# Causal attention and gated feed-forward, with layer norms, over batch pairs

A Trainium2 kernel in raw Bass, and a series of changes to it. Each change is traced through the code, then its result is given.

The kernel handles two batches per pair and, while it computes attention for pair i, runs the feed-forward of pair i - 1 on the same engines. Each pair is 36 ticks of three parts, and every engine walks the same ticks and parts; `feed_forward_order` spreads the gate, up and down products over them. Matmul operands are split into high and low pieces by the scalar engine (`ACT.Copy`) and by a subtraction on the vector or gpsimd engine. Eight PSUM tensors of one bank each hold the gate, up, two down, score, turned-probability, value and turn results. Ordering between engines is by counting semaphores, most of whose targets are computed from the pair, tick and tile indices.

## The inputs

The reference program's inputs, by name, type and shape:

~~~text
x: float32 [16, 256, 512]
ctx_2048: float32 [16, 256, 512]
L0_ffn_w_gate: float32 [2048, 512]
L0_ffn_w_up: float32 [2048, 512]
L0_ffn_w_down: float32 [512, 2048]
~~~

## The kernel

This version passes the check below.

~~~python
from contextlib import ExitStack
import concourse.bass as bass
from concourse import mybir
F32 = mybir.dt.float32
F32R = mybir.dt.float32r
BF16 = mybir.dt.bfloat16
F16 = mybir.dt.float16
ALU = mybir.AluOpType
ACT = mybir.ActivationFunctionType
AX = mybir.AxisListType
P = 128
HEADS, HD = 16, 32
EPS = 1e-5
SCALE = HD ** -0.5
NEG = -3.0e38
P_SCALE = 2.0 ** 15
VP = HD + 1
T_PAIR = 4
H_PAIR = 2 * HEADS
FILLS = H_PAIR // 4
LAG_T, LAG_V = 1, 2
MM_TICK = 16
PARTS = ((0, 6), (6, 11), (11, 16))
STACK_INC = 16 * 12
USES = FILLS + T_PAIR
INPUT_NORM = {9: 1, 25: 2}
VALUES = {2: (0, 1), 12: (1, 0), 18: (1, 1), 28: (2, 0)}
Y_STATS = {(21, 2): 0, (33, 2): 1}
Y_NORM = {(33, 1): 0, (34, 1): 1, (34, 2): 2, (35, 1): 3}
Y_TURNED = {(34, 0): 0, (34, 1): 1, (35, 1): 2, (35, 2): 3}
Y_LO = {(34, 2): 0, (35, 0): 1, (35, 1): 2, (35, 2): 3}
def feed_forward_order(h_tiles, groups, kd):
    order = []
    per = h_tiles // groups
    for g in range(groups + 1):
        for i in range(per if g < groups else 0):
            j = g * per + i
            order += [("gate", j, 0, c) for c in range(3 * kd)]
            if i == 0 and g > 0:
                order += [("down", g - 1, t, c) for t in range(T_PAIR) for c in range(3 * per)]
            order += [("up", j, 0, c) for c in range(3 * kd)]
    order += [("down", groups - 1, t, c) for t in range(T_PAIR) for c in range(3 * per)]
    return order
def build(nc, x, ctx, gu_w, dn_w, out):
    batches, seq, dim = x.shape
    h_tiles = gu_w.shape[0]
    kd = dim // P
    groups = dn_w.shape[0]
    per = h_tiles // groups
    pairs = batches // 2
    assert seq == 2 * P and dim == HEADS * HD == 4 * P and batches % 2 == 0 and per == 2
    order = feed_forward_order(h_tiles, groups, kd)
    ticks = len(order) // MM_TICK
    assert ticks * MM_TICK == len(order) and ticks >= H_PAIR + LAG_V
    ends = {}
    for n, (kind, a, b, c) in enumerate(order):
        if c == (3 * kd if kind != "down" else 3 * per) - 1:
            part = next(i for i, (lo, hi) in enumerate(PARTS) if lo <= n % MM_TICK < hi)
            ends.setdefault((n // MM_TICK, part), []).append((kind, a, b))
    x_pair = x.rearrange("(i b) (t p) d -> i p (b t) d", b=2, p=P)
    out_pair = out.rearrange("(i b) (t p) d -> i p (b t) d", b=2, p=P)
    x_batch = x.rearrange("b (t p) d -> b p t d", p=P)
    ctx_batch = ctx.rearrange("b (t p) d -> b p t d", p=P)
    with ExitStack() as stack:
        def sb(name, shape, dt=F32):
            return stack.enter_context(nc.sbuf_tensor(name, shape, dt))
        def ps(name, shape=(P, 512), dt=F32):
            return stack.enter_context(nc.psum_tensor(name, list(shape), dt))
        def sem(name):
            return stack.enter_context(nc.semaphore(name))
        gu_hi = sb("gu_hi", [P, h_tiles, 2, kd, P], F32R)
        dn_hi = sb("dn_hi", [P, h_tiles, dim], F32R)
        gu_raw = sb("gu_raw", [P, 2, kd, P])
        dn_raw = sb("dn_raw", [P, per, dim])
        gu_lo = sb("gu_lo", [P, 2, 2, kd, P], F32R)
        dn_lo = sb("dn_lo", [P, per, dim], F32R)
        yt_hi = sb("yt_hi", [P, kd, T_PAIR * P], F32R)
        yt_lo = sb("yt_lo", [P, kd, T_PAIR * P], F32R)
        h_hi = sb("h_hi", [P, per, T_PAIR * P], F32R)
        h_lo = sb("h_lo", [P, per, T_PAIR * P], F32R)
        h_full = sb("h_full", [P, 2, T_PAIR * P])
        x_ffn = sb("x_ffn", [P, T_PAIR, dim])
        x_att = sb("x_att", [P, T_PAIR, dim])
        x_in = sb("x_in", [P, 2, dim])
        ctx_in = sb("ctx_in", [P, 2, dim])
        split = sb("split", [P, 4, 2 * P], F32R)
        stacks = sb("stacks", [P, 2, 4, 2, 2 * P], F32R)
        v_parts = sb("v_parts", [P, 2, HEADS, 3, VP], BF16)
        v_rest = sb("v_rest", [P, 2, HEADS // 2, HD])
        probs = sb("probs", [P, 2, 3 * P])
        pt_hi = sb("pt_hi", [P, 2, 3 * P], F16)
        pt_lo = sb("pt_lo", [P, 2, 3 * P], F16)
        heads_out = sb("heads_out", [P, 2, 4, VP])
        quotient = sb("quotient", [P, 2, 4])
        y_in = sb("y_in", [P, dim])
        neg_max = sb("neg_max", [P, 2, 2])
        in_stats, y_stats = sb("in_stats", [P, 2, 6]), sb("y_stats", [P, 2, 6])
        in_moments, y_moments = sb("in_moments", [P, 2, 2]), sb("y_moments", [P, T_PAIR, 2])
        in_var, y_var = sb("in_var", [P, 2]), sb("y_var", [P, T_PAIR])
        in_rstd, y_rstd = sb("in_rstd", [P, 2]), sb("y_rstd", [P, T_PAIR])
        minus_half = sb("minus_half", [P, 2])
        mask = sb("mask", [P, 2 * P])
        ident = sb("ident", [P, P])
        gate_ps, up_ps = ps("gate_ps"), ps("up_ps")
        down_ps = [ps("down_ps0"), ps("down_ps1")]
        score_ps, pt_ps, pv_ps, turn_ps = ps("score_ps"), ps("pt_ps"), ps("pv_ps"), ps("turn_ps")
        x_in_loaded, ctx_loaded, x_att_loaded = sem("x_in_loaded"), sem("ctx_loaded"), sem("x_att_loaded")
        x_ffn_loaded, out_stored = sem("x_ffn_loaded"), sem("out_stored")
        gu_loaded, dn_loaded = sem("gu_loaded"), sem("dn_loaded")
        stack_loaded = [sem("stack_loaded0"), sem("stack_loaded1")]
        scores_done, pt_done, pv_done, turned = sem("scores_done"), sem("pt_done"), sem("pv_done"), sem("turned")
        gate_done, up_done, down_done = sem("gate_done"), sem("up_done"), sem("down_done")
        masked, pt_lo_done, pv_reduced = sem("masked"), sem("pt_lo_done"), sem("pv_reduced")
        quotient_done, heads_scaled, x_att_added = sem("quotient_done"), sem("heads_scaled"), sem("x_att_added")
        in_stats_done, in_moments_done, in_var_done, in_normed = (
            sem("in_stats_done"), sem("in_moments_done"), sem("in_var_done"), sem("in_normed"))
        y_stats_done, y_moments_done, y_var_done, y_normed = (
            sem("y_stats_done"), sem("y_moments_done"), sem("y_var_done"), sem("y_normed"))
        turn_lo_done = sem("turn_lo_done")
        gate_free, up_free, down_free = sem("gate_free"), sem("up_free"), sem("down_free")
        exp_done, pt_hi_done, turn_hi_done = sem("exp_done"), sem("pt_hi_done"), sem("turn_hi_done")
        tanh_done, h_hi_done = sem("tanh_done"), sem("h_hi_done")
        v1_done, v2_done, gu_hi_done, dn_hi_done = sem("v1_done"), sem("v2_done"), sem("gu_hi_done"), sem("dn_hi_done")
        zeroed, consts_ready = sem("zeroed"), sem("consts_ready")
        in_rstd_done, y_rstd_done = sem("in_rstd_done"), sem("y_rstd_done")
        v_rest_done, v_ready = sem("v_rest_done"), sem("v_ready")
        h_lo_done, gu_lo_done, dn_lo_done = sem("h_lo_done"), sem("gu_lo_done"), sem("dn_lo_done")
        sp_passed, dve_passed = sem("sp_passed"), sem("dve_passed")
        block = stack.enter_context(nc.Block())
        def starts(i, k=0):
            return isinstance(i, int) and i == 0 and k == 0
        def row(array, i):
            if isinstance(i, int):
                return array[i]
            names = "abcd"[:len(array.shape) - 1]
            return array[bass.ds(i, 1)].rearrange(f"z {' '.join(names)} -> (z a) {' '.join(names[1:])}")
        def fill_at(t, more):
            return t // 4 + 1 if t % 4 == 0 and t < (H_PAIR if more else H_PAIR - 4) else None
        def fill_use(i, g):
            return USES * i + g
        def y_use(i, tile, more):
            return USES * i + (FILLS + 1 if more else FILLS) + tile
        def gates_ended(t, part):
            before = (t, part - 1) if part else (t - 1, 2)
            return [a for kind, a, _ in ends.get(before, []) if kind == "gate"]
        @block.sync
        def _(sp):
            def load_batch(i, b):
                n = 2 * i + b
                if not starts(i, b):
                    sp.wait_ge(turned, USES * i + 4 * b)
                    sp.sem_inc(sp_passed, 1)
                    sp.wait_ge(v_ready, 2 * n)
                    sp.sem_inc(sp_passed, 1)
                sp.dma_start(x_in[:], row(x_batch, n)).then_inc(x_in_loaded, 16)
                sp.dma_start(ctx_in[:], row(ctx_batch, n)).then_inc(ctx_loaded, 16)
            def fill_stack(i, g):
                sp.wait_ge(turn_lo_done, fill_use(i, g) + 1)
                sp.sem_inc(sp_passed, 1)
                if not (isinstance(i, int) and FILLS * i + g < 2):
                    sp.wait_ge(scores_done, H_PAIR * i + 4 * (g - 1))
                for r, parts in enumerate((slice(0, 3, 2), slice(0, 4, 3), slice(1, 3, 1))):
                    for j in range(4):
                        sp.dma_start(stacks[HD * r:HD * r + HD, g % 2, j, :, :].bitcast(F32),
                                     split[HD * j:HD * j + HD, parts, :].bitcast(F32)).then_inc(stack_loaded[g % 2], 16)
            def load_gu(j):
                sp.dma_start(gu_raw[:], gu_w[j]).then_inc(gu_loaded, 16)
            def load_dn(k):
                sp.dma_start(dn_raw[:], dn_w[k]).then_inc(dn_loaded, 16)
            def hand_over(i):
                sp.wait_ge(y_normed, T_PAIR * i)
                sp.dma_start(x_ffn[:], x_att[:]).then_inc(x_ffn_loaded, 16)
            def load_pair(i):
                if not starts(i):
                    sp.wait_ge(x_ffn_loaded, 16 * i)
                    sp.sem_inc(sp_passed, 1)
                sp.dma_start(x_att[:], row(x_pair, i)).then_inc(x_att_loaded, 16)
            def attention(i, t, more):
                if fill_at(t, more) is not None:
                    fill_stack(i, fill_at(t, more))
                if t == 8:
                    load_batch(i, 1)
                if t == 24 and more:
                    load_batch(i, 2)
            def feed_forward(i, t, last):
                for part in range(3):
                    for kind, a, b in ends.get((t, part), []):
                        if kind == "up" and not (last and a + 3 >= h_tiles):
                            sp.wait_ge(gu_lo_done, h_tiles * (i - 1) + a + 3)
                            load_gu((a + 3) % h_tiles)
                        if kind == "down" and b == T_PAIR - 1 and not (last and a + 2 >= groups):
                            sp.wait_ge(dn_lo_done, groups * (i - 1) + a + 2)
                            load_dn((a + 2) % groups)
            def store(i):
                for tile in range(T_PAIR):
                    sp.wait_ge(down_free, 2 + groups * T_PAIR * i - T_PAIR + tile + 1)
                    sp.sem_inc(sp_passed, 1)
                    sp.dma_start(row(out_pair, i - 1)[:, tile, :], x_ffn[:, tile, :]).then_inc(out_stored, 16)
                sp.wait_ge(out_stored, 16 * T_PAIR * i)
                sp.sem_inc(sp_passed, 1)
            load_batch(0, 0)
            load_gu(0)
            load_dn(0)
            load_pair(0)
            fill_stack(0, 0)
            for t in range(ticks):
                attention(0, t, True)
                if t + 1 < h_tiles + 3:
                    if t + 1 <= h_tiles:
                        sp.wait_ge(gu_hi_done, t + 1)
                    else:
                        sp.wait_ge(gu_lo_done, t + 1 - h_tiles)
                    load_gu((t + 1) % h_tiles)
                if t % 2 == 1 and t // 2 + 1 < groups + 2:
                    if t // 2 + 1 <= groups:
                        sp.wait_ge(dn_hi_done, t // 2 + 1)
                    else:
                        sp.wait_ge(dn_lo_done, t // 2 + 1 - groups)
                    load_dn((t // 2 + 1) % groups)
            def pair(i, more):
                hand_over(i)
                load_pair(i)
                for t in range(ticks):
                    attention(i, t, more)
                    feed_forward(i, t, False)
                store(i)
            with sp.Fori(1, pairs - 1) as i:
                pair(i, True)
            pair(pairs - 1, False)
            hand_over(pairs)
            for t in range(ticks):
                feed_forward(pairs, t, True)
            store(pairs)
        @block.tensor
        def _(pe):
            def turn_qk(i, g):
                if g % 4 == 0:
                    pe.wait_ge(in_normed, 2 * (2 * i + g // 4) + 2)
                    pe.wait_ge(ctx_loaded, 16 * (2 * i + g // 4) + 16)
                if not starts(i, g):
                    pe.wait_ge(turn_lo_done, fill_use(i, g))
                c = (g % 4) * P
                for n, source in enumerate((x_in, ctx_in)):
                    for tile in range(2):
                        mm = pe.transpose(turn_ps[:, (2 * n + tile) * P:(2 * n + tile + 1) * P],
                                          source[:, tile, c:c + P], ident[:])
                mm.then_inc(turned, 1)
            def scores(i, t):
                if t % 4 == 0:
                    pe.wait_ge(stack_loaded[t // 4 % 2], STACK_INC * (FILLS // 2 * i + t // 8 + 1))
                if not starts(i, t):
                    pe.wait_ge(masked, 2 * (H_PAIR * i + t))
                s = stacks[0:3 * HD, t // 4 % 2, t % 4]
                for tile in range(2):
                    mm = pe.matmul(score_ps[:, tile * 2 * P:(tile + 1) * 2 * P],
                                   s[:, 0, tile * P:(tile + 1) * P], s[:, 1, :], start=True, stop=True)
                mm.then_inc(scores_done, 1)
            def turn_probs(i, t):
                pe.wait_ge(exp_done, 2 * (H_PAIR * i + t) + 2)
                if not starts(i, t):
                    pe.wait_ge(pt_lo_done, H_PAIR * i + t)
                for n in range(3):
                    mm = pe.transpose(pt_ps[:, n * P:(n + 1) * P], probs[:, t % 2, n * P:(n + 1) * P], ident[:])
                mm.then_inc(pt_done, 1)
            def values(i, t):
                if t % 8 == 0:
                    pe.wait_ge(v_ready, 4 * i + t // 8 + 1)
                pe.wait_ge(pt_lo_done, H_PAIR * i + t + 1)
                if not starts(i, t):
                    pe.wait_ge(pv_reduced, H_PAIR * i + t)
                for tile, blocks in enumerate((((0, 0),), ((1, 0), (2, 1)))):
                    for n, (b, keys) in enumerate(blocks):
                        for part in (pt_hi, pt_lo):
                            mm = pe.matmul(pv_ps[:, tile * 3 * VP:(tile + 1) * 3 * VP],
                                           part[:, t % 2, b * P:(b + 1) * P],
                                           v_parts[:, keys, t % HEADS].rearrange("p a v -> p (a v)"),
                                           start=(n == 0 and part is pt_hi),
                                           stop=(n == len(blocks) - 1 and part is pt_lo))
                mm.then_inc(pv_done, 1)
            def turn_y(i, tile, more):
                pe.wait_ge(y_normed, T_PAIR * i + tile + 1)
                if tile != 1:
                    pe.wait_ge(turn_lo_done, y_use(i, tile, more) - (1 if tile else 0))
                for k in range(kd):
                    mm = pe.transpose((turn_ps, score_ps)[tile % 2][:, k * P:(k + 1) * P],
                                      y_in[:, k * P:(k + 1) * P], ident[:])
                mm.then_inc(turned, 1)
            def product(i, n):
                kind, a, b, c = order[n]
                if kind == "down":
                    hh, term = divmod(c, 3)
                    if c == 0:
                        pe.wait_ge(down_free, groups * T_PAIR * (i - 1) + a * T_PAIR + b + 1)
                    if b == 0 and c == 0:
                        pe.wait_ge(dn_lo_done, groups * (i - 1) + a + 1)
                    if b == 0 and term == 0:
                        pe.wait_ge(h_lo_done, 2 + h_tiles * (i - 1) + per * a + hh + 1)
                    mm = pe.matmul(down_ps[b % 2][:], (h_lo if term == 1 else h_hi)[:, hh, b * P:(b + 1) * P],
                                   dn_lo[:, hh] if term == 2 else dn_hi[:, per * a + hh],
                                   start=(c == 0), stop=(c == 3 * per - 1))
                    if c == 3 * per - 1:
                        mm.then_inc(down_done, 1)
                    return
                u = 0 if kind == "gate" else 1
                k, term = divmod(c, 3)
                if c == 0:
                    pe.wait_ge((gate_free, up_free)[u], h_tiles * (i - 1) + a + 1)
                if c == 0 and u == 0:
                    pe.wait_ge(gu_lo_done, h_tiles * (i - 1) + a + 1)
                mm = pe.matmul((gate_ps, up_ps)[u][:],
                               gu_lo[:, a % 2, u, k] if term == 2 else gu_hi[:, a, u, k],
                               (yt_lo if term == 1 else yt_hi)[:, k, :], start=(c == 0), stop=(c == 3 * kd - 1))
                if c == 3 * kd - 1:
                    mm.then_inc((gate_done, up_done)[u], 1)
            def pair(i, attend=True, feed=True, more=True):
                if feed:
                    pe.wait_ge(turn_lo_done, USES * i + (1 if attend else 0))
                for t in range(ticks):
                    for part, (lo, hi) in enumerate(PARTS):
                        if attend and part == 0 and t < H_PAIR:
                            scores(i, t)
                        if attend and part == 0 and fill_at(t, more) is not None:
                            turn_qk(i, fill_at(t, more))
                        if attend and part == 1 and 0 <= t - LAG_T < H_PAIR:
                            turn_probs(i, t - LAG_T)
                        if attend and part == 2 and 0 <= t - LAG_V < H_PAIR:
                            values(i, t - LAG_V)
                        if attend and (t, part) in Y_TURNED:
                            turn_y(i, Y_TURNED[t, part], more)
                        if feed:
                            for n in range(MM_TICK * t + lo, MM_TICK * t + hi):
                                product(i, n)
            pe.wait_ge(consts_ready, 3)
            turn_qk(0, 0)
            pair(0, feed=False)
            pe.wait_ge(gu_hi_done, h_tiles)
            pe.wait_ge(dn_hi_done, groups)
            with pe.Fori(1, pairs - 1) as i:
                pair(i)
            pair(pairs - 1, more=False)
            pair(pairs, attend=False)
        @block.vector
        def _(dve):
            def input_norm(i, b):
                n = 2 * i + b
                dve.wait_ge(x_in_loaded, 16 * n + 16)
                for tile in range(2):
                    dve.bn_stats(in_stats[:, tile, :], x_in[:, tile, :]).then_inc(in_stats_done, 1)
                dve.wait_ge(in_stats_done, 2 * n + 2)
                dve.sem_inc(dve_passed, 1)
                for tile in range(2):
                    dve.bn_aggr(in_moments[:, tile, :], in_stats[:, tile, :]).then_inc(in_moments_done, 1)
                dve.wait_ge(in_moments_done, 2 * n + 2)
                dve.tensor_scalar(in_var[:], in_moments[:, :, 1], EPS, None, ALU.add).then_inc(in_var_done, 1)
                dve.wait_ge(in_rstd_done, n + 1)
                for tile in range(2):
                    dve.tensor_scalar(x_in[:, tile, :], x_in[:, tile, :], in_moments[:, tile, 0:1],
                                      in_rstd[:, tile:tile + 1], ALU.subtract, ALU.mult).then_inc(in_normed, 1)
            def y_stats_of(i, half):
                dve.wait_ge(x_att_added, FILLS * i + 4 * half + 4)
                for tile in range(2):
                    dve.bn_stats(y_stats[:, tile, :], x_att[:, 2 * half + tile, :]).then_inc(y_stats_done, 1)
                dve.wait_ge(y_stats_done, 4 * i + 2 * half + 2)
                dve.sem_inc(dve_passed, 1)
                for tile in range(2):
                    dve.bn_aggr(y_moments[:, 2 * half + tile, :], y_stats[:, tile, :]).then_inc(y_moments_done, 1)
                dve.wait_ge(y_moments_done, 4 * i + 2 * half + 2)
                dve.tensor_scalar(y_var[:, 2 * half:2 * half + 2], y_moments[:, 2 * half:2 * half + 2, 1], EPS, None, ALU.add).then_inc(y_var_done, 1)
            def y_norm(i, tile, more):
                if tile % 2 == 0:
                    dve.wait_ge(y_rstd_done, 2 * i + tile // 2 + 1)
                if tile:
                    dve.wait_ge(turned, y_use(i, tile, more))
                dve.tensor_scalar(y_in[:], x_att[:, tile, :], y_moments[:, tile, 0:1],
                                  y_rstd[:, tile:tile + 1], ALU.subtract, ALU.mult).then_inc(y_normed, 1)
            def mask_scores(i, t):
                dve.wait_ge(scores_done, H_PAIR * i + t + 1)
                if not (isinstance(i, int) and H_PAIR * i + t < 2):
                    dve.wait_ge(pt_done, H_PAIR * i + t - 1)
                dve.sem_inc(dve_passed, 1)
                for tile, (lo, hi, m) in enumerate(((0, P, P), (P, 3 * P, 0))):
                    dve.tensor_tensor_reduce(probs[:, t % 2, lo:hi], score_ps[:, tile * 2 * P:tile * 2 * P + hi - lo],
                                             mask[:, m:], -SCALE, -NEG, ALU.add, ALU.min,
                                             neg_max[:, t % 2, tile:tile + 1]).then_inc(masked, 1)
            def split_qk_lo(i, g):
                use = fill_use(i, g)
                dve.wait_ge(turn_hi_done, use + 1)
                dve.tensor_tensor(split[:, 1:4:2, :], turn_ps[:].rearrange("p (a n) -> p a n", a=2),
                                  split[:, 0:4:2, :].bitcast(F32), ALU.subtract).then_inc(turn_lo_done, 1)
            def split_y_lo(i, tile, more):
                dve.wait_ge(turn_hi_done, y_use(i, tile, more) + 1)
                cols = slice(tile * P, (tile + 1) * P)
                dve.tensor_tensor(yt_lo[:, :, cols], (turn_ps, score_ps)[tile % 2][:].rearrange("p (k n) -> p k n", k=kd),
                                  yt_hi[:, :, cols].bitcast(F32), ALU.subtract).then_inc(turn_lo_done, 1)
            def split_probs_lo(i, t):
                dve.wait_ge(pt_hi_done, H_PAIR * i + t + 1)
                dve.scalar_tensor_tensor(out=pt_lo[:, t % 2, :], in0=pt_ps[:, 0:3 * P], scalar=P_SCALE,
                                         in1=pt_hi[:, t % 2, :], op0=ALU.mult, op1=ALU.subtract
                                         ).then_inc(pt_lo_done, 1)
            def collect_head(i, t):
                dve.wait_ge(pv_done, H_PAIR * i + t + 1)
                if t % 4 == 0 and not starts(i, t):
                    dve.wait_ge(x_att_added, FILLS * i + t // 4)
                dve.tensor_reduce(heads_out[:, :, t % 4, :],
                                  pv_ps[:, 0:6 * VP].rearrange("p (q a v) -> p q v a", q=2, a=3),
                                  AX.X, ALU.add).then_inc(pv_reduced, 1)
                if t % 4 < 3:
                    return
                g = t // 4
                dve.wait_ge(pv_reduced, H_PAIR * i + t + 1)
                dve.reciprocal(quotient[:], heads_out[:, :, :, HD]).then_inc(quotient_done, 1)
                dve.wait_ge(quotient_done, FILLS * i + g + 1)
                dve.tensor_tensor(heads_out[:, :, :, 0:HD], heads_out[:, :, :, 0:HD],
                                  quotient[:].unsqueeze(3).broadcast_to([P, 2, 4, HD]), ALU.mult
                                  ).then_inc(heads_scaled, 1)
                if g == 0:
                    dve.wait_ge(x_att_loaded, 16 * i + 16)
                dve.wait_ge(heads_scaled, FILLS * i + g + 1)
                xs = x_att[:, 2 * (g // 4):2 * (g // 4) + 2, (g % 4) * P:(g % 4 + 1) * P].rearrange(
                    "p q (h d) -> p q h d", h=4)
                dve.tensor_tensor(xs, xs, heads_out[:, :, :, 0:HD], ALU.add).then_inc(x_att_added, 1)
            def gated(i, j):
                n = h_tiles * (i - 1) + j
                dve.wait_ge(tanh_done, n + 1)
                hf = h_full[:, j % 2, :]
                dve.scalar_tensor_tensor(out=hf, in0=hf, scalar=1.0, in1=gate_ps[:], op0=ALU.add, op1=ALU.mult
                                         ).then_inc(gate_free, 1)
            def hidden(i, j):
                n = h_tiles * (i - 1) + j
                dve.wait_ge(up_done, n + 1)
                dve.wait_ge(gate_free, n + 2)
                hf = h_full[:, j % 2, :]
                dve.scalar_tensor_tensor(out=hf, in0=hf, scalar=0.5, in1=up_ps[:], op0=ALU.mult, op1=ALU.mult
                                         ).then_inc(up_free, 1)
            def add_down(i, k, tile):
                n = groups * T_PAIR * (i - 1) + T_PAIR * k + tile
                dve.wait_ge(down_done, n + 1)
                if k == 0 and tile == 0:
                    dve.wait_ge(x_ffn_loaded, 16 * i)
                if k:
                    dve.wait_ge(down_free, 2 + n - T_PAIR + 1)
                dve.tensor_tensor(x_ffn[:, tile, :], x_ffn[:, tile, :], down_ps[tile % 2][:], ALU.add
                                  ).then_inc(down_free, 1)
            def pair(i, attend=True, feed=True, more=True):
                for t in range(ticks):
                    for part in range(3):
                        if attend and part == 0 and t < H_PAIR:
                            mask_scores(i, t)
                        if attend and part == 1 and fill_at(t, more) is not None:
                            split_qk_lo(i, fill_at(t, more))
                        if attend and part == 1 and 0 <= t - LAG_T < H_PAIR:
                            split_probs_lo(i, t - LAG_T)
                        if attend and part == 2 and 0 <= t - LAG_V < H_PAIR:
                            collect_head(i, t - LAG_V)
                        if attend and part == 2 and t in INPUT_NORM and (more or INPUT_NORM[t] == 1):
                            input_norm(i, INPUT_NORM[t])
                        if attend and (t, part) in Y_STATS:
                            y_stats_of(i, Y_STATS[t, part])
                        if attend and (t, part) in Y_NORM:
                            y_norm(i, Y_NORM[t, part], more)
                        if feed:
                            for j in gates_ended(t, part):
                                gated(i, j)
                            for kind, a, b in ends.get((t, part), []):
                                if kind == "up":
                                    hidden(i, a)
                                if kind == "down":
                                    add_down(i, a, b)
                        if attend and (t, part) in Y_LO:
                            split_y_lo(i, Y_LO[t, part], more)
            dve.sem_inc(gate_free, 1)
            dve.sem_inc(up_free, 1)
            dve.sem_inc(down_free, 2)
            dve.wait_ge(consts_ready, 3)
            input_norm(0, 0)
            split_qk_lo(0, 0)
            pair(0, feed=False)
            with dve.Fori(1, pairs - 1) as i:
                pair(i)
            pair(pairs - 1, more=False)
            pair(pairs, attend=False)
        @block.scalar
        def _(act):
            def exponentials(i, t):
                for tile, (lo, hi) in enumerate(((0, P), (P, 3 * P))):
                    act.wait_ge(masked, 2 * (H_PAIR * i + t) + tile + 1)
                    p = probs[:, t % 2, lo:hi]
                    act.activation(p, p, ACT.Exp, bias=neg_max[:, t % 2, tile:tile + 1], scale=-1.0
                                   ).then_inc(exp_done, 1)
            def split_qk_hi(i, g):
                act.wait_ge(turned, fill_use(i, g) + 1)
                if not starts(i, g):
                    act.wait_ge(stack_loaded[(g - 1) % 2], STACK_INC * (FILLS // 2 * i + (g - 1) // 2 + 1))
                act.activation(split[:, 0:4:2, :], turn_ps[:].rearrange("p (a n) -> p a n", a=2), ACT.Copy
                               ).then_inc(turn_hi_done, 1)
            def split_y_hi(i, tile, more):
                act.wait_ge(turned, y_use(i, tile, more) + 1)
                if tile == 0 and not starts(i):
                    act.wait_ge(up_done, h_tiles * i)
                act.activation(yt_hi[:, :, tile * P:(tile + 1) * P],
                               (turn_ps, score_ps)[tile % 2][:].rearrange("p (k n) -> p k n", k=kd), ACT.Copy
                               ).then_inc(turn_hi_done, 1)
            def split_probs_hi(i, t):
                act.wait_ge(pt_done, H_PAIR * i + t + 1)
                if not (isinstance(i, int) and H_PAIR * i + t < 2):
                    act.wait_ge(pv_done, H_PAIR * i + t - 1)
                act.activation(pt_hi[:, t % 2, :], pt_ps[:, 0:3 * P], ACT.Copy, scale=P_SCALE
                               ).then_inc(pt_hi_done, 1)
            def values_first(i, b, half):
                n = 2 * i + b
                act.wait_ge(ctx_loaded, 16 * n + 16)
                if not starts(i, b):
                    act.wait_ge(pv_done, HEADS * n - HEADS // 2 + 8 * half)
                h = slice(8 * half, 8 * half + 8)
                act.activation(v_parts[:, :, h, 0, 0:HD],
                               ctx_in[:].rearrange("p t (h d) -> p t h d", h=HEADS)[:, :, h, :], ACT.Copy
                               ).then_inc(v1_done, 1)
            def values_second(i, b, half):
                act.wait_ge(v_rest_done, 2 * (2 * i + b) + half + 1)
                act.activation(v_parts[:, :, 8 * half:8 * half + 8, 1, 0:HD], v_rest[:], ACT.Copy
                               ).then_inc(v2_done, 1)
            def tanh(i, j):
                n = h_tiles * (i - 1) + j
                act.wait_ge(gate_done, n + 1)
                act.wait_ge(h_lo_done, n + 1)
                act.activation(h_full[:, j % 2, :], gate_ps[:], ACT.Tanh, scale=0.5).then_inc(tanh_done, 1)
            def split_h_hi(i, j):
                act.wait_ge(up_free, h_tiles * (i - 1) + j + 2)
                act.activation(h_hi[:, j % per, :], h_full[:, j % 2, :], ACT.Copy).then_inc(h_hi_done, 1)
            def weights_hi(t):
                if t < h_tiles:
                    act.wait_ge(gu_loaded, 16 * t + 16)
                    act.activation(gu_hi[:, t], gu_raw[:], ACT.Copy).then_inc(gu_hi_done, 1)
                if t % 2 == 0 and t // 2 < groups:
                    act.wait_ge(dn_loaded, 16 * (t // 2) + 16)
                    act.activation(dn_hi[:, t // 2 * per:(t // 2 + 1) * per], dn_raw[:], ACT.Copy
                                   ).then_inc(dn_hi_done, 1)
            def pair(i, attend=True, feed=True, more=True, load=False):
                for t in range(ticks):
                    for part in range(3):
                        if attend and part == 0 and t < H_PAIR:
                            exponentials(i, t)
                        if attend and part == 0 and fill_at(t, more) is not None:
                            split_qk_hi(i, fill_at(t, more))
                        if attend and part == 1 and 0 <= t - LAG_T < H_PAIR:
                            split_probs_hi(i, t - LAG_T)
                        if attend and part == 1 and t in VALUES and (more or VALUES[t][0] < 2):
                            values_first(i, *VALUES[t])
                        if attend and part == 2 and t in VALUES and (more or VALUES[t][0] < 2):
                            values_second(i, *VALUES[t])
                        if feed:
                            for kind, a, b in ends.get((t, part), []):
                                if kind == "gate":
                                    tanh(i, a)
                                if kind == "up":
                                    split_h_hi(i, a)
                        if attend and (t, part) in Y_LO:
                            split_y_hi(i, Y_LO[t, part], more)
                        if load and part == 2:
                            weights_hi(t)
            act.wait_ge(consts_ready, 3)
            values_first(0, 0, 0)
            split_qk_hi(0, 0)
            values_second(0, 0, 0)
            pair(0, feed=False, load=True)
            with act.Fori(1, pairs - 1) as i:
                pair(i)
            pair(pairs - 1, more=False)
            pair(pairs, attend=False)
        @block.gpsimd
        def _(pool):
            def input_rstd(i, b):
                pool.wait_ge(in_var_done, 2 * i + b + 1)
                pool.tensor_tensor(in_rstd[:], in_var[:], minus_half[:], ALU.pow).then_inc(in_rstd_done, 1)
            def y_rstd_of(i, half):
                pool.wait_ge(y_var_done, 2 * i + half + 1)
                pool.tensor_tensor(y_rstd[:, 2 * half:2 * half + 2], y_var[:, 2 * half:2 * half + 2], minus_half[:], ALU.pow).then_inc(y_rstd_done, 1)
            def values_rest(i, b, half):
                h = slice(8 * half, 8 * half + 8)
                pool.wait_ge(v1_done, 2 * (2 * i + b) + half + 1)
                if not starts(i, 2 * b + half):
                    pool.wait_ge(v_ready, 2 * (2 * i + b) + half)
                pool.tensor_tensor(v_rest[:], ctx_in[:].rearrange("p t (h d) -> p t h d", h=HEADS)[:, :, h, :],
                                   v_parts[:, :, h, 0, 0:HD], ALU.subtract).then_inc(v_rest_done, 1)
            def values_third(i, b, half):
                pool.wait_ge(v2_done, 2 * (2 * i + b) + half + 1)
                h = slice(8 * half, 8 * half + 8)
                pool.tensor_tensor(v_parts[:, :, h, 2, 0:HD], v_rest[:], v_parts[:, :, h, 1, 0:HD],
                                   ALU.subtract).then_inc(v_ready, 1)
            def split_h_lo(i, j):
                pool.wait_ge(h_hi_done, h_tiles * (i - 1) + j + 1)
                pool.tensor_tensor(h_lo[:, j % per, :], h_full[:, j % 2, :], h_hi[:, j % per, :].bitcast(F32),
                                   ALU.subtract).then_inc(h_lo_done, 1)
            def weights_gu_lo(n, j):
                pool.wait_ge(gu_loaded, 16 * (h_tiles + n + 1))
                pool.tensor_tensor(gu_lo[:, j % 2].rearrange("p u k n -> p (u k n)"),
                                   gu_raw[:].rearrange("p u k n -> p (u k n)"),
                                   gu_hi[:, j].bitcast(F32).rearrange("p u k n -> p (u k n)"), ALU.subtract
                                   ).then_inc(gu_lo_done, 1)
            def weights_dn_lo(n, k):
                pool.wait_ge(dn_loaded, 16 * (groups + n + 1))
                pool.tensor_tensor(dn_lo[:], dn_raw[:], dn_hi[:, per * k:per * (k + 1)].bitcast(F32), ALU.subtract
                                   ).then_inc(dn_lo_done, 1)
            def pair(i, attend=True, feed=True, more=True, load=False):
                for t in range(ticks):
                    for part in range(3):
                        if attend and part == 1 and t in VALUES and (more or VALUES[t][0] < 2):
                            values_rest(i, *VALUES[t])
                        if attend and part == 2 and t in VALUES and (more or VALUES[t][0] < 2):
                            values_third(i, *VALUES[t])
                        if attend and part == 2 and t in INPUT_NORM and (more or INPUT_NORM[t] == 1):
                            input_rstd(i, INPUT_NORM[t])
                        if attend and (t, part) in Y_STATS:
                            y_rstd_of(i, Y_STATS[t, part])
                        if feed:
                            for kind, a, b in ends.get((t, part), []):
                                if kind == "up":
                                    split_h_lo(i, a)
                                    if i is not pairs or a + 2 < h_tiles:
                                        pool.wait_ge(up_done, h_tiles * (i - 1) + a + 1)
                                        weights_gu_lo(h_tiles * (i - 1) + a + 2, (a + 2) % h_tiles)
                                if kind == "down" and b == T_PAIR - 1 and (i is not pairs or a + 1 < groups):
                                    pool.wait_ge(down_done, T_PAIR * (groups * (i - 1) + a + 1))
                                    weights_dn_lo(groups * (i - 1) + a + 1, (a + 1) % groups)
                        if load and part == 2 and h_tiles <= t < h_tiles + 2:
                            pool.wait_ge(gu_hi_done, t - h_tiles + 1)
                            weights_gu_lo(t - h_tiles, t - h_tiles)
                        if load and part == 2 and t == h_tiles + 2:
                            pool.wait_ge(dn_hi_done, 1)
                            weights_dn_lo(0, 0)
            pool.sem_inc(h_lo_done, 2)
            pool.memset(minus_half[:], -0.5)
            pool.memset(ident[:], 0.0).then_inc(zeroed, 1)
            pool.memset(mask[:], 0.0).then_inc(zeroed, 1)
            pool.memset(v_parts[:].rearrange("p t h a v -> p (t h a v)"), 0.0).then_inc(zeroed, 1)
            pool.wait_ge(zeroed, 3)
            pool.affine_select(out=ident[:], in_=ident[:], compare_op=ALU.not_equal, fill=1.0, base=0,
                               pattern=[[-1, P]], channel_multiplier=1).then_inc(consts_ready, 1)
            pool.affine_select(out=mask[:, P:], in_=mask[:, P:], compare_op=ALU.is_ge, fill=NEG, base=0,
                               pattern=[[-1, P]], channel_multiplier=1).then_inc(consts_ready, 1)
            pool.memset(v_parts[:, :, :, 0, HD], 1.0).then_inc(consts_ready, 1)
            values_rest(0, 0, 0)
            input_rstd(0, 0)
            values_third(0, 0, 0)
            pair(0, feed=False, load=True)
            with pool.Fori(1, pairs - 1) as i:
                pair(i)
            pair(pairs - 1, more=False)
            pair(pairs, attend=False)
def kernel(x, ctx_2048, L0_ffn_w_gate, L0_ffn_w_up, L0_ffn_w_down):
    import numpy as np
    import concourse.bacc as bacc
    from concourse.bass_utils import run_bass_kernel_spmd
    x, ctx = np.ascontiguousarray(x), np.ascontiguousarray(ctx_2048)
    hidden, dim = L0_ffn_w_gate.shape
    h_tiles, kd = hidden // P, dim // P
    gu = np.stack([np.asarray(w).reshape(h_tiles, P, kd, P) for w in (L0_ffn_w_gate, L0_ffn_w_up)])
    gu = np.ascontiguousarray(gu.transpose(1, 4, 0, 3, 2))
    dn = np.ascontiguousarray(np.asarray(L0_ffn_w_down).reshape(dim, h_tiles // 2, 2, P).transpose(1, 3, 2, 0))
    nc = bacc.Bacc("TRN2", target_bir_lowering=False, num_devices=1)
    arrays = {"x_dram": x, "ctx_dram": ctx, "gu_dram": gu, "dn_dram": dn}
    args = [nc.dram_tensor(n, a.shape, mybir.dt.from_np(a.dtype), kind="ExternalInput").ap()
            for n, a in arrays.items()]
    out = nc.dram_tensor("out_dram", x.shape, F32, kind="ExternalOutput").ap()
    build(nc, *args, out)
    r = run_bass_kernel_spmd(nc, [arrays], core_ids=[0])
    return r.results[0]["out_dram"]
~~~

## The check

Each version is built for the chip and then run in the instruction-level simulator with its race detector on. The run must end, and the outputs must be finite and agree with the reference within bounds. A version can fail by a data race (a PSUM bank conflict among them), a semaphore race, a deadlock, NaN or inf, wrong values, a read of memory that it has not written, or a refusal by the build. The simulator fills memory that was never written with NaN and refuses most reads of bytes that still belong to an earlier tile.

## Change 1, to the kernel above

This one passes the check and is taken as given; a later change starts from it.

~~~diff
--- before.py
+++ after.py
@@ -478,7 +478,7 @@
             with dve.Fori(1, pairs - 1) as i:
                 pair(i)
             pair(pairs - 1, more=False)
-            pair(pairs, attend=False)
+            pair(pairs, attend=False, more=False)
         @block.scalar
         def _(act):
             def exponentials(i, t):
@@ -566,7 +566,7 @@
             with act.Fori(1, pairs - 1) as i:
                 pair(i)
             pair(pairs - 1, more=False)
-            pair(pairs, attend=False)
+            pair(pairs, attend=False, more=False)
         @block.gpsimd
         def _(pool):
             def input_rstd(i, b):
~~~

## Change 2, to the kernel above

~~~diff
--- before.py
+++ after.py
@@ -23,8 +23,9 @@
 PARTS = ((0, 6), (6, 11), (11, 16))
 STACK_INC = 16 * 12
 USES = FILLS + T_PAIR
-INPUT_NORM = {9: 1, 25: 2}
+INPUT_NORM = {10: 1, 26: 2}
 VALUES = {2: (0, 1), 12: (1, 0), 18: (1, 1), 28: (2, 0)}
+PIECES_READ = 13
 Y_STATS = {(21, 2): 0, (33, 2): 1}
 Y_NORM = {(33, 1): 0, (34, 1): 1, (34, 2): 2, (35, 1): 3}
 Y_TURNED = {(34, 0): 0, (34, 1): 1, (35, 1): 2, (35, 2): 3}
~~~

The change moves the two `INPUT_NORM` entries one tick later, to 10 and 26, and adds an unused constant `PIECES_READ`. Two things are to be checked: whether `in_normed` reaches the counts `turn_qk` awaits at ticks 12 and 28 without a circular wait, and whether `input_norm` and `input_rstd` meet through `in_var_done` and `in_rstd_done` with each engine's earlier work able to finish.

`turn_qk(i, 4)` at tick 12 awaits `in_normed` 4i + 4, and `turn_qk(i, 8)` at tick 28 awaits 4i + 6. `input_norm(i, 1)` and `input_norm(i, 2)` each add two, now in part 2 of ticks 10 and 26, reaching just those counts. Before its `input_norm` the vector engine needs tensor steps of tick 10 or 26 and earlier, such as `values` behind `collect_head`. The tensor engine issues all of these before the turns of ticks 12 and 28, so no circle forms.

`input_norm(i, 1)` first awaits the load the sync engine issues at tick 8, behind `turned` 12i + 4, `v_ready` 4i + 2 and `fill_stack(i, 3)`, whose low split the vector engine made at `(8, 1)`. Batch 2's load is issued at tick 24, behind `turned` 12i + 8 and `v_ready` 4i + 4 from tick 18. Both engines read the same `INPUT_NORM`, and both place the step before that part's feed-forward work. What gpsimd must finish first lies in earlier parts, which the vector engine has passed, so `in_var_done` n + 1 is answered by `in_rstd_done` n + 1.

Verdict: it passes the check.

Result: the version passed the check.

## Change 3, to the kernel above

~~~diff
--- before.py
+++ after.py
@@ -456,8 +456,6 @@
                             input_norm(i, INPUT_NORM[t])
                         if attend and (t, part) in Y_STATS:
                             y_stats_of(i, Y_STATS[t, part])
-                        if attend and (t, part) in Y_NORM:
-                            y_norm(i, Y_NORM[t, part], more)
                         if feed:
                             for j in gates_ended(t, part):
                                 gated(i, j)
@@ -468,6 +466,8 @@
                                     add_down(i, a, b)
                         if attend and (t, part) in Y_LO:
                             split_y_lo(i, Y_LO[t, part], more)
+                        if attend and (t, part) in Y_NORM:
+                            y_norm(i, Y_NORM[t, part], more)
             dve.sem_inc(gate_free, 1)
             dve.sem_inc(up_free, 1)
             dve.sem_inc(down_free, 2)
@@ -478,7 +478,7 @@
             with dve.Fori(1, pairs - 1) as i:
                 pair(i)
             pair(pairs - 1, more=False)
-            pair(pairs, attend=False)
+            pair(pairs, attend=False, more=False)
         @block.scalar
         def _(act):
             def exponentials(i, t):
~~~

The change moves the vector engine's `y_norm` behind the feed-forward steps and `split_y_lo` of the same part, and passes `more=False` to its closing pair. Two things are to be checked: whether `split_y_lo` gets its `turn_hi_done` count without the `y_norm` now behind it, and whether the `up_done` and `down_done` awaited before `y_norm` come from products the tensor engine issues without needing that `y_normed`.

Parts `(34, 2)` and `(35, 1)` hold both a `split_y_lo` and a `y_norm`. At `(34, 2)` tile 0's split needs `split_y_hi`, which needs `turn_y` of `(34, 0)`, which needs the `y_norm` of `(33, 1)`. At `(35, 1)` tile 2's split leads back to the `y_norm` of `(34, 2)`. Each split depends on a `y_norm` of an earlier part, so the first place holds.

The schedule ends at `(35, 2)`: 36 ticks, 576 products, 16 hidden tiles. The last down group takes products 552 to 575, so up 15 takes 540 to 551. Part `(34, 1)` starts at product 550, so up 15 ends there. In that part the vector engine now runs `hidden(i, 15)`, which awaits `up_done` 16i, before `y_norm(i, 1, more)`. The tensor engine runs `turn_y(i, 1, more)`, which awaits `y_normed` 4i + 2, before its products. `y_normed` stands at 4i + 1, products 550 and 551 wait behind it, and `up_done` stays one short. Pair 0 has `feed=False`, so the circle closes in pair 1.

Verdict: it deadlocks.

Result: the version deadlocked.

~~~text
DeadlockException: Deadlock detected!
simulate(): machine quiescent with 19 timeline(s) still parked — deadlock:
  Core 0: DVE waits for PE, PE waits for DVE.
  The program has branches, so an instruction said to be still to come may never run.
  Core 0: DVE is stuck at I-6277 (RegisterAlu, just before kernel.py:433): up_done (Sem114) is 15 and must be >= 16. PE I-1506 (Matmult, kernel.py:310) adds 1 on each pass of its loop, and PE is stuck in that loop at I-3023; 47 more instructions would add to it.
  Cor
~~~

## Change 4, to the kernel above

~~~diff
--- before.py
+++ after.py
@@ -30,16 +30,19 @@
 Y_TURNED = {(34, 0): 0, (34, 1): 1, (35, 1): 2, (35, 2): 3}
 Y_LO = {(34, 2): 0, (35, 0): 1, (35, 1): 2, (35, 2): 3}
 def feed_forward_order(h_tiles, groups, kd):
+    per, steps = h_tiles // groups, 3 * kd
+    piece = steps // T_PAIR
+    def down(g, tile):
+        return [("down", g, tile, c) for c in range(3 * per)]
     order = []
-    per = h_tiles // groups
-    for g in range(groups + 1):
-        for i in range(per if g < groups else 0):
-            j = g * per + i
-            order += [("gate", j, 0, c) for c in range(3 * kd)]
-            if i == 0 and g > 0:
-                order += [("down", g - 1, t, c) for t in range(T_PAIR) for c in range(3 * per)]
-            order += [("up", j, 0, c) for c in range(3 * kd)]
-    order += [("down", groups - 1, t, c) for t in range(T_PAIR) for c in range(3 * per)]
+    for j in range(h_tiles):
+        order += [("gate", j, 0, c) for c in range(steps)]
+        for tile in range(T_PAIR):
+            if j % per == 0 and j > 0:
+                order += down(j // per - 1, tile)
+            order += [("up", j, 0, c) for c in range(piece * tile, piece * (tile + 1))]
+    for tile in range(T_PAIR):
+        order += down(groups - 1, tile)
     return order
 def build(nc, x, ctx, gu_w, dn_w, out):
     batches, seq, dim = x.shape
@@ -107,6 +110,7 @@
         x_in_loaded, ctx_loaded, x_att_loaded = sem("x_in_loaded"), sem("ctx_loaded"), sem("x_att_loaded")
         x_ffn_loaded, out_stored = sem("x_ffn_loaded"), sem("out_stored")
         gu_loaded, dn_loaded = sem("gu_loaded"), sem("dn_loaded")
+        w_loaded = [sem(f"w_loaded{n}") for n in range(4)]
         stack_loaded = [sem("stack_loaded0"), sem("stack_loaded1")]
         scores_done, pt_done, pv_done, turned = sem("scores_done"), sem("pt_done"), sem("pv_done"), sem("turned")
         gate_done, up_done, down_done = sem("gate_done"), sem("up_done"), sem("down_done")
~~~

The change reorders `feed_forward_order` so that down tiles alternate with quarter pieces of the up product at each group boundary, and adds four unused semaphores `w_loaded`. Two things are to be checked: whether `up_ps` keeps its partial sum across the down products issued between pieces, and whether `h_hi`, `h_lo` and `dn_lo` stay unchanged until the down tiles that read them have finished.

Each of the eight `ps` tensors is [128, 512] F32, 2 KiB a partition, one whole bank. A piece is 12 // 4 = 3 products, so a boundary runs four times six down products and three up products. For the up product `c` still goes 0 to 11 in order, with `start` only at 0. The down products write `down_ps`, and the Trainium skill ("PSUM — Partial Sum Buffer") says an opening matmul clears written bits in its own bank only. The sum in `up_ps` therefore keeps accumulating.

`split_h_hi(i, 2g)` overwrites `h_hi` slot 0 after `hidden(i, 2g)`, which awaits up 2g's `up_done`. That product's last piece follows down tile 3 of group g - 1, and matmuls complete in program order, so all readers are through; `split_h_lo` follows by `h_hi_done`. `weights_dn_lo` awaits `down_done` for all four tiles before rewriting `dn_lo`. At a boundary, tile b + 2 starts 13 products after tile b ends, at least two parts after the `add_down` that frees its bank, so no circle forms.

Verdict: it passes the check.

Result: the version passed the check.

## Change 5, on top of change 1

~~~diff
--- before.py
+++ after.py
@@ -314,7 +314,7 @@
                     mm.then_inc((gate_done, up_done)[u], 1)
             def pair(i, attend=True, feed=True, more=True):
                 if feed:
-                    pe.wait_ge(turn_lo_done, USES * i + (1 if attend else 0))
+                    pe.wait_ge(turn_lo_done, USES * i + 1 if more else USES * i)
                 for t in range(ticks):
                     for part, (lo, hi) in enumerate(PARTS):
                         if attend and part == 0 and t < H_PAIR:
@@ -338,7 +338,7 @@
             with pe.Fori(1, pairs - 1) as i:
                 pair(i)
             pair(pairs - 1, more=False)
-            pair(pairs, attend=False)
+            pair(pairs, attend=False, more=False)
         @block.vector
         def _(dve):
             def input_norm(i, b):
@@ -646,7 +646,7 @@
             with pool.Fori(1, pairs - 1) as i:
                 pair(i)
             pair(pairs - 1, more=False)
-            pair(pairs, attend=False)
+            pair(pairs, attend=False, more=False)
 def kernel(x, ctx_2048, L0_ffn_w_gate, L0_ffn_w_up, L0_ffn_w_down):
     import numpy as np
     import concourse.bacc as bacc
~~~

The change makes the tensor engine's opening `turn_lo_done` wait depend on `more` instead of `attend`, and passes `more=False` to the closing pair on the tensor and gpsimd engines. Two things are to be checked: whether the products of `pair(pairs - 1, more=False)` read `yt_lo` only after the preceding pair's last `split_y_lo`, and whether `turn_lo_done` can reach the count `pair(pairs)` awaits.

Write i for pairs - 1. The preceding pair's four `split_y_lo` steps bring `turn_lo_done` to 12i - 2, 12i - 1, 12i and 12i + 1. The opening wait is now 12i, but `turn_qk(i, 1)` at tick 0 awaits `fill_use(i, 1)`, 12i + 1, ahead of the first product, so `yt_lo` is complete when read. Pair i then adds seven fills and four tiles, reaching 12i + 12, which is the count `pair(pairs)` awaits.

What decides is `scores(i, 0)`, which stands before `turn_qk(i, 1)`. Count 12i comes from tile 2, so tile 3's split may still be running. `turn_y` put tile 3 in `score_ps`, and `split_y_hi` reads it there on the scalar engine. `scores(i, 0)` awaits only `stack_loaded` for the fill of tick 28 and `masked` 64i from tick 31, neither of which follows that read. The tensor engine writes the `score_ps` bank while the scalar engine reads it. The Trainium skill ("PSUM — Partial Sum Buffer") says the hardware does not arbitrate this and colliding reads mostly get wrong data.

Verdict: it fails with a data race.

Result: the version failed with a data race.

~~~text
PsumBankConflict: PSUM bank conflict (core 0): PE WRITE(score_ps) and the earlier Activation READ(score_ps) both use PSUM bank 4, partitions 0-31, and nothing orders them: the earlier instruction is Activation instruction #1031 and engine PE is only synchronized with Activation instructions through #1030. Two engines may not access one 2048-byte PSUM bank within the same 32-partition quadrant at the same time, reads included and whether or not their bytes overlap (here partitions 0-127 on Activation and 0-127 on PE): the bank is one single-ported RAM per partition and the hardware does not arbitrate. On trn2 the NEFF runs to completion and NRT reports TRAINIUM_NC_ERROR_TYPE_PSUM_COLLISION (NRT_EXEC_COMPLETED_WITH_ERR, code 1004), a colliding read can return corrupted data and a colliding Activation or DVE write is mostly dropped; measured for every pairing of a PE write, an Activation read or write and a DVE read or write in one block, clean across quadrants and across banks. Order the two with a semaphore wait, or put them on different banks. (neuron-cc's scheduler fences such pairs, in a pass concourse does not run; Tile serializes the accesses to each PSUM bank.)
[cut]
~~~
